# A change to a kernel

A Trainium2 kernel in raw Bass for eight cores. Each change is traced through the code before it is run; then its result is given, and at the end why.

## The inputs

From the reference program:

~~~python
kernel_name = 'mk_seq_postln_d1_jaxref_1024_95b335'
~~~

The reference program's inputs, by name, type and shape, before any split over the cores:

~~~text
L0_attn_x: float32 [2, 8192, 1024]
L0_attn_W_in: float32 [1024, 1024]
L0_attn_b_in: float32 [1024]
L0_attn_log_A: float32 [16, 64]
L0_attn_B_p: float32 [16, 64]
L0_attn_C_p: float32 [16, 64]
L0_attn_W_out: float32 [1024, 1024]
L0_attn_b_out: float32 [1024]
L0_attn_gamma: float32 [1024]
L0_attn_beta: float32 [1024]
L0_ffn_W_fc: float32 [4096, 1024]
L0_ffn_b_fc: float32 [4096]
L0_ffn_A_fc: float32 [16, 1024]
L0_ffn_B_fc: float32 [4096, 16]
L0_ffn_W_proj: float32 [1024, 4096]
L0_ffn_b_proj: float32 [1024]
L0_ffn_A_proj: float32 [16, 4096]
L0_ffn_B_proj: float32 [1024, 16]
~~~

## The kernel

This version passes the check below. Parts that the changes do not touch are left out, as marked.

~~~python
import contextlib
import numpy as np
import ml_dtypes
import concourse.bass as bass
import concourse.mybir as mybir
from concourse.bass_utils import run_bass_kernel_spmd
F32 = mybir.dt.float32
BF16 = mybir.dt.bfloat16
AF = mybir.ActivationFunctionType
ALU = mybir.AluOpType
AX = mybir.AxisListType.X
NCORES = 8
B, S, D = 2, 8192, 1024
TPC = B * S // NCORES
HALO = 512
NCH = D // 128
TT = 512
NT = TPC // TT
NB = TPC // 128
FF = 4096
NFCH = FF // 128
EPS = 1e-5
MAGIC = float(np.float32(1.5 * 2.0 ** 23))
C_BIN, C_LOGA, C_BP, C_CP = 0, 8, 16, 24
FCORD = [2, 6, 3, 7, 0, 4, 1, 5]
GPOS = {q: p for p, q in enumerate(FCORD)}
def gslot(m):
# ... lines 28 to 33 stand in the diff
    dt = lambda n, shp, dty, kind: nc.dram_tensor(n, shp, dty, kind=kind).ap()
    xTt = dt("xTt", [NT + 1, 128, 4096], F32, "ExternalInput")
    xtok = dt("xtok", [NB, 128, D], F32, "ExternalInput")
    winE = dt("winE", [128, 8, D], F32, "ExternalInput")
    woutT = dt("woutT", [128, 8, D], F32, "ExternalInput")
    wfcQ = dt("wfcQ", [8, 128, 4096], F32, "ExternalInput")
    wpjP = dt("wpjP", [8, 128, 4096], F32, "ExternalInput")
    afc4 = dt("afc4", [128, D], F32, "ExternalInput")
    bfc4 = dt("bfc4", [128, 2 * D], F32, "ExternalInput")
    apj4 = dt("apj4", [128, D], F32, "ExternalInput")
    bpj4 = dt("bpj4", [128, 2 * D], F32, "ExternalInput")
    cvec = dt("cvec", [128, 65], F32, "ExternalInput")
    bout = dt("bout", [1, D], F32, "ExternalInput")
    gam = dt("gam", [1, D], F32, "ExternalInput")
    bet = dt("bet", [1, D], F32, "ExternalInput")
    bpj = dt("bpj", [1, D], F32, "ExternalInput")
    identf = dt("identf", [128, 128], F32, "ExternalInput")
    identb = dt("identb", [128, 128], BF16, "ExternalInput")
    onesb = dt("onesb", [128, 128], BF16, "ExternalInput")
    yout = dt("yout", [TPC, D], F32, "ExternalOutput")
    aspill = dt("aspill", [NB, 128, D], F32, "Internal")
    es = contextlib.ExitStack()
    with es:
        sb = lambda n, shp, dty: es.enter_context(nc.sbuf_tensor(n, shp, dty))
        sm = lambda n: es.enter_context(nc.semaphore(n))
        addr = lambda h: nc.lookup_mloc(h).addr
        gat = lambda n, shp, dty, h, off=0: nc.alloc_sbuf_tensor_at(n, shp, dty, offset=addr(h) + off)
        wfc = [sb(f"wfc{i}", [128, 2, 8, 512], BF16) for i in range(4)]
        wpj = [sb(f"wpj{i}", [128, 2, 4, D], BF16) for i in range(4)]
        ybuf = [sb(f"ybuf{i}", [128, NCH, TT], BF16) for i in range(NT)]
        G = sb("G", [128, NFCH, TT], BF16)
        lnr = [sb(f"lnr{i}", [128, D], F32) for i in range(4)]
        srb = sb("srb", [128, 2, TT], F32)
        la = sb("la", [128, 2 * D], BF16)
# ... lines 68 to 74 left out
        smx = sb("smx", [128, 2], F32)
        sscal = sb("sscal", [128, 4], F32)
        carry = sb("carry", [128, 8], F32)
        nhalf = sb("nhalf", [128, 1], F32)
        mag = sb("mag", [128, 1], F32)
        veps = sb("veps", [128, 1], F32)
        st6 = sb("st6", [128, 2, 6], F32)
        mv1 = sb("mv1", [128, NB, 2], F32)
        sum2 = sb("sum2", [128, NB], F32)
        nmu2 = sb("nmu2", [128, NB], F32)
        ssq2 = sb("ssq2", [128, NB], F32)
        mv3 = sb("mv3", [128, NB, 2], F32)
        rs1 = sb("rs1", [128, NB], F32)
        rs2 = sb("rs2", [128, NB], F32)
        nb2 = sb("nb2", [128, NB], F32)
        rs3 = sb("rs3", [128, NB], F32)
        rawq = [gat(f"rawq{q}", [128, 4096], F32, wfc[q]) for q in range(4)]
# ... lines 92 to 99 stand in the diff
              gat("xr2", [128, NCH, TT], BF16, G)]
        gbc = gat("gbc", [128, D], F32, wpj[3])
        bbc = gat("bbc", [128, D], F32, wpj[3], 4096)
        bsp = gat("bsp", [128, D], BF16, wpj[3], 8192)
        idf = gat("idf", [128, 128], F32, wpj[3], 10240)
        onb = gat("onb", [128, 128], BF16, wpj[3], 10752)
# ... lines 106 to 112 stand in the diff
        fb = lambda n: pF[:, 512 * (n % 3):512 * (n % 3) + 512]
        pT = pF[:, 1536:2048].bitcast(BF16)
        pM = [pF[:, 1024:1152], pO[0][:, 0:128]]
        pH = lambda i: pF[:, 1024 * (i % 2):1024 * (i % 2) + 1024]
        opair = lambda *key: pO[O_IDX[key] % 2]
        d_const = sm("d_const")
        d_bout = sm("d_bout")
        d_idb = sm("d_idb")
        d_gb = sm("d_gb")
        d_x = [sm("d_x0"), sm("d_x1"), sm("d_x2")]
        d_win = [sm(f"d_win{i}") for i in range(4)]
        d_wout = sm("d_wout")
        d_lb = sm("d_lb")
# ... lines 126 to 138 stand in the diff
        c_nh = sm("c_nh")
        c_la = sm("c_la")
        f_full = sm("f_full")
        f_free = sm("f_free")
        o_full = sm("o_full")
        o_free = sm("o_free")
        k_full = sm("k_full")
        k_free = sm("k_free")
        h_full = sm("h_full")
        h_free = sm("h_free")
        t_full = sm("t_full")
        t_free = sm("t_free")
        s_scan = sm("s_scan")
        s_carry = sm("s_carry")
        s_yc = sm("s_yc")
        s_amax = sm("s_amax")
        s_mx = sm("s_mx")
        s_mxt = sm("s_mxt")
        s_scal = sm("s_scal")
# ... lines 158 to 164 left out
        l_pw2 = sm("l_pw2")
        l_rs1 = sm("l_rs1")
        l_t = sm("l_t")
        l_mu2 = sm("l_mu2")
        l_sq2 = sm("l_sq2")
        l_rs2 = sm("l_rs2")
        l_zb = sm("l_zb")
        e_a = sm("e_a")
        e_st = sm("e_st")
        e_mv = sm("e_mv")
        e_ve = sm("e_ve")
        e_z = sm("e_z")
        e_rs = sm("e_rs")
        e_out = sm("e_out")
        col = lambda base, c: sv[:, base + c:base + c + 1]
        WG = 8 * (NT + 1)
        fcg = lambda t, p: WG + 32 * t + p
        XSLOT = [1, 0, 2, 1, 0]
        C_BFC, C_HM = 32, 64
        qdst = lambda q: wfc[q % 4][:, q // 4, :, :]
        OCT = {0: (0, 0), 1: (1, 0), 2: (2, 0), 3: (0, 1), 4: (1, 1), 5: (2, 1), 6: (3, 0), 7: (3, 1)}
        pdst = lambda i: wpj[OCT[i // 4][0]][:, OCT[i // 4][1], i % 4, :]
        def praw(i):
# ... lines 188 to 196 stand in the diff
                fold_no[(q, k)] = len(fold_no)
        with nc.Block() as block:
            @block.sync
            def _(q):
                q.dma_start(out=sv[:], in_=cvec).then_inc(d_const, 16)
                q.wait_ge(c_nh, 1)
                for p in (0, 32, 64):
                    q.dma_start(out=lnr[0][p:p + 1, :], in_=bout).then_inc(d_bout, 16)
                q.dma_start(out=idb[:], in_=identb).then_inc(d_idb, 16)
                q.dma_start(out=onb[:], in_=onesb).then_inc(d_idb, 16)
                q.dma_start(out=idf[:], in_=identf).then_inc(d_idb, 16)
                def load_q(n):
                    q.dma_start(out=rawq[n][:], in_=wfcQ[n]).then_inc(d_q[n], 16)
                def load_x(b):
                    if b >= 4:
                        q.wait_ge(d_sp[b % 4], 16 * (b // 4))
                        q.wait_ge(l_zb, b - 3)
                    q.dma_start(out=lnr[b % 4][:], in_=xtok[b]).then_inc(d_xb[b % 4], 16)
                def spill(b):
                    q.wait_ge(o_free, O_IDX[("W", b)] + 1)
                    q.dma_start(out=aspill[b], in_=lnr[b % 4][:]).then_inc(d_sp[b % 4], 16)
                def load_p(n):
                    o, s = PORD[n]
                    if n == 0:
                        q.wait_ge(k_free, fold_no[(6, 7)] + 1)
                    elif n == 1:
                        q.wait_ge(k_free, fold_no[(7, 7)] + 1)
                    elif n == 7:
                        q.wait_ge(o_full, O_IDX[("W", 15)] + 1)
                    else:
# ... lines 227 to 247 stand in the diff
                q.wait_ge(s_carry, WG)
                q.wait_ge(s_yc, 32)
                q.dma_start(out=araw[:], in_=afc4).then_inc(d_la, 16)
                spill(0)
                spill(1)
# ... lines 253 to 306 stand in the diff
                    x = xr[XSLOT[n + 1]]
                    g.dma_start(out=x[:].rearrange("p c n -> p (c n)"), in_=xTt[n + 1]).then_inc(d_x[XSLOT[n + 1]], 16)
                load_tile(-1)
                for i in range(4):
                    g.dma_start(out=win[:, 2 * i:2 * i + 2, :, :].rearrange("p e c n -> p e (c n)"),
                                in_=winE[:, 2 * i:2 * i + 2, :]).then_inc(d_win[i], 16)
                g.memset(nhalf[:], -0.5)
                g.memset(lnr[0][:], 0.0).then_inc(c_nh, 1)
                load_tile(0)
                load_tile(1)
                g.wait_ge(d_bout, 48)
                g.memset(bsp[96:128, :], 0.0)
                g.drain()
                g.tensor_copy(bt[:], lnr[0][:])
                g.drain()
                g.tensor_copy(bsp[0:32, :], lnr[0][0:32, :])
                g.drain()
                g.tensor_tensor(lnr[0][:], lnr[0][:], bt[:], ALU.subtract)
                g.drain()
                g.tensor_copy(bsp[32:64, :], lnr[0][32:64, :])
                g.drain()
                g.tensor_copy(bt[64:96, :], lnr[0][64:96, :])
                g.drain()
                g.tensor_tensor(bsp[64:96, :], lnr[0][64:96, :], bt[64:96, :], ALU.subtract).then_inc(c_bsp, 1)
# ... lines 331 to 353 stand in the diff
                    g.wait_ge(l_pw2, b + 1)
                    g.tensor_tensor(nb2[:, b:b + 1], nmu2[:, b:b + 1], rs2[:, b:b + 1], ALU.mult).then_inc(l_rs2, 1)
                def rstd3(b):
                    g.wait_ge(e_mv, b + 1)
                    if b:
                        g.wait_ge(e_rs, b)
                    else:
                        g.wait_ge(l_pw2, NB)
                    g.tensor_scalar(veps[:], mv3[:, b, 1:2], EPS, None, ALU.add).then_inc(e_ve, 1)
                    g.wait_ge(e_ve, b + 1)
                    g.tensor_tensor(rs3[:, b:b + 1], veps[:], nhalf[:], ALU.pow).then_inc(e_rs, 1)
# ... lines 365 to 376 stand in the diff
                        g.wait_ge(k_full, 64)
# ... lines 378 to 385 stand in the diff
                    g.tensor_tensor(a[:], a[:], bpb[:], ALU.add).then_inc(e_a, 1)
                    if b >= 1:
                        rstd3(b - 1)
                rstd3(NB - 1)
            @block.tensor
            def _(t):
                def w_in(n):
                    xs = xr[XSLOT[n + 1]]
                    t.wait_ge(d_x[XSLOT[n + 1]], 16 if n < 2 else 32)
                    for e in range(NCH):
                        k0 = 8 * (n + 1) + e
                        if n < 0 and e % 2 == 0:
                            t.wait_ge(d_win[e // 2], 16)
                        if k0 >= 3:
                            t.wait_ge(f_free, k0 - 2)
                        for k in range(NCH):
                            mm = t.matmul(fb(k0), win[:, e, k, :], xs[:, k, :],
                                          start=(k == 0), stop=(k == NCH - 1))
                        mm.then_inc(f_full, 1)
                def o_wait(*key):
                    n = O_IDX[key]
# ... lines 407 to 430 stand in the diff
                        t.wait_ge(t_free, b)
                    for c in range(NCH):
                        mm = t.transpose(pT[:, 128 * c:128 * c + 128], zbf[:, b % 2, 128 * c:128 * c + 128], idb[:])
                    mm.then_inc(t_full, 1)
                def maxima(w):
                    t.wait_ge(s_mx, w + 1)
                    if w == 0:
                        t.wait_ge(f_free, WG)
# ... lines 439 to 447 stand in the diff
                        t.matmul(fb(n), la[:, c:c + 128], lb[:, 512 * (q % 4):512 * (q % 4) + 512],
                                 start=True, stop=True).then_inc(k_full, 1)
                def fold_pj(i):
                    if i == 0:
                        t.wait_ge(f_free, fcg(1, 0))
                    if i == 1:
                        t.wait_ge(t_free, NB)
                    if i >= 2:
                        t.wait_ge(h_free, i - 1)
                    for h in range(2):
                        c = D * (i // 16) + 512 * h
                        mm = t.matmul(pH(i)[:, 512 * h:512 * h + 512], la[:, 128 * (i % 16):128 * (i % 16) + 128],
                                      lb[:, c:c + 512], start=True, stop=True)
                    mm.then_inc(h_full, 1)
                def fc(tt, pos):
                    q = FCORD[pos]
                    if tt == 0:
                        t.wait_ge(k_free, 64)
                    if pos == 0:
                        t.wait_ge(t_free, 4 * tt + 4)
                    for mm_ in range(4):
                        n = fcg(tt, 4 * pos + mm_)
                        if tt == 1 and pos == 0 and mm_ < 3:
                            t.wait_ge(h_free, 32)
                        else:
                            t.wait_ge(f_free, n - 2)
                        for k in range(NCH):
                            mm = t.matmul(fb(n), qdst(q)[:, k, 128 * mm_:128 * mm_ + 128], ybuf[tt][:, k, :],
                                          start=(k == 0), stop=(k == NCH - 1))
                        mm.then_inc(f_full, 1)
                def proj_mm(b, h, m, first, last):
                    return t.matmul(opair("R", b)[:, 512 * h:512 * h + 512],
                                    G[:, gslot(m), 128 * (b % 4):128 * (b % 4) + 128],
                                    pdst(m)[:, 512 * h:512 * h + 512], start=first, stop=last)
                def proj(b):
                    o_wait("R", b)
                    for n in range(NFCH):
                        m = 4 * FCORD[n // 4] + n % 4
                        if b % 4 == 0:
                            t.wait_ge(f_free, fcg(b // 4, n + 1))
                        for h in range(2):
                            mm = proj_mm(b, h, m, n == 0, n == NFCH - 1)
                    mm.then_inc(o_full, 1)
                for n in range(-1, NT):
                    w_in(n)
                w_out(0)
                w_out(1)
# ... lines 495 to 522 stand in the diff
                fold_pj(1)
                o_wait("R", 0)
                o_wait("R", 1)
                for m in range(NFCH):
                    t.wait_ge(h_free, m + 1)
                    for b in range(2):
                        for h in range(2):
                            mm = proj_mm(b, h, m, m == 0, m == NFCH - 1)
                        if m == NFCH - 1:
                            mm.then_inc(o_full, 1)
                    if m + 2 < NFCH:
                        fold_pj(m + 2)
                proj(2)
                proj(3)
                for tt in range(1, NT):
                    for p in range(8):
                        fc(tt, p)
# ... lines 540 to 542 left out
            def _(s):
# ... lines 544 to 550 left out
                def evac_u(n):
                    e = n % 8
                    s.wait_ge(f_full, n + 1)
                    if n >= 4:
                        s.wait_ge(s_scan, n - 3)
                    s.activation(ub[:, n % 4, :], fb(n), AF.Identity, bias=cbb[:, e:e + 1],
                                 scale=cb[:, e:e + 1]).then_inc(f_free, 1)
                def y_cast(n):
                    s.wait_ge(s_scan, n + 1)
                    s.activation(ybuf[n // 8 - 1][:, n % 8, :], srb[:, n % 2, :], AF.Identity).then_inc(s_yc, 1)
                def z_square(b):
                    s.wait_ge(l_mu2, b + 1)
                    if b >= 2:
                        s.wait_ge(t_full, b - 1)
                    s.activation(zbf[:, b % 2, :], lnr[b % 4][:], AF.Square, bias=nmu2[:, b:b + 1],
                                 accum_out=ssq2[:, b:b + 1]).then_inc(l_sq2, 1)
                def z_cast(b):
                    s.wait_ge(l_rs2, b + 1)
                    if b >= 2:
                        s.wait_ge(t_full, b - 1)
                    s.activation(zbf[:, b % 2, :], lnr[b % 4][:], AF.Identity, scale=rs2[:, b:b + 1],
                                 bias=nb2[:, b:b + 1]).then_inc(l_zb, 1)
                def z_t(b):
                    s.wait_ge(t_full, b + 1)
                    s.activation(ybuf[b // 4][:, :, 128 * (b % 4):128 * (b % 4) + 128],
                                 pT.rearrange("p (c n) -> p c n", c=NCH), AF.Identity).then_inc(t_free, 1)
                def pass1_fc(q):
                    for j in range(4):
                        v = rawq[q][:, 1024 * j:1024 * j + 1024]
                        s.activation(v, v, AF.Identity, scale=sscal[:, 0:1], bias=mag[:]).then_inc(s_p1, 1)
                def pass1_pj(i):
# ... lines 582 to 591 stand in the diff
                    q = FCORD[p // 4]
                    m = 4 * q + p % 4
                    s.wait_ge(f_full, n + 1)
                    if tt and p == 0:
                        s.wait_ge(o_full, O_IDX[("R", 4 * tt - 1)] + 1)
                    s.activation(G[:, p, :], fb(n), AF.Gelu, bias=col(C_BFC, m),
                                 scale=sscal[:, 1:2]).then_inc(f_free, 1)
                for n in range(WG):
                    evac_u(n)
                    if n - 2 >= 8:
                        y_cast(n - 2)
                y_cast(WG - 2)
                y_cast(WG - 1)
# ... lines 605 to 645 stand in the diff
                        gelu(tt, p)
            @block.vector
            def _(v):
                v.memset(mag[:], MAGIC)
                v.wait_ge(d_const, 16)
                v.tensor_tensor(cb[:], sv[:, C_CP:C_CP + 8], sv[:, C_BP:C_BP + 8], ALU.mult).then_inc(c_cb, 1)
                v.wait_ge(c_cb, 1)
                v.tensor_tensor(cbb[:], cb[:], sv[:, C_BIN:C_BIN + 8], ALU.mult).then_inc(c_cb, 1)
                v.wait_ge(c_dec, 1)
                def scan(n):
                    e = n % 8
                    v.wait_ge(f_free, n + 1)
                    if n >= 10:
                        v.wait_ge(s_yc, n - 9)
                    if n >= 2:
                        v.wait_ge(s_carry, n - 1)
                    v.tensor_tensor_scan(srb[:, n % 2, :], decay[:, e:e + 1].broadcast_to([128, TT]),
                                         ub[:, n % 4, :], carry[:, e:e + 1] if n >= 8 else 0.0,
                                         ALU.mult, ALU.add).then_inc(s_scan, 1)
                def keep(n):
                    e = n % 8
                    v.wait_ge(s_scan, n + 1)
                    if n < 8:
                        v.tensor_tensor(carry[:, e:e + 1], srb[:, n % 2, TT - 1:TT], col(C_HM, 0),
                                        ALU.mult).then_inc(s_carry, 1)
                    else:
                        v.tensor_copy(carry[:, e:e + 1], srb[:, n % 2, TT - 1:TT]).then_inc(s_carry, 1)
                def amax_q(q, h):
                    if h == 0:
                        v.wait_ge(d_q[q], 16)
                    v.tensor_reduce(samax[:, 2 * q + h:2 * q + h + 1], rawq[q][:, 2048 * h:2048 * h + 2048], AX,
                                    ALU.max, apply_absolute_value=True).then_inc(s_amax, 1)
                def amax_p(n, h):
# ... lines 679 to 681 left out
                    v.tensor_reduce(samax[:, 16 + 2 * o + h:17 + 2 * o + h],
                                    rawp[s][:, 2 * h:2 * h + 2, :], mybir.AxisListType.XY,
# ... lines 684 to 687 left out
                def scales(w):
# ... lines 689 to 695 left out
                    v.tensor_single_scalar(sscal[:, 2 * w:2 * w + 1], sscal[:, 2 * w:2 * w + 1], 127.0,
                                           ALU.mult).then_inc(s_scal, 1)
                    v.wait_ge(s_scal, w + 1)
# ... lines 699 to 702 left out
                    if w == 0:
                        v.wait_ge(c_la, 1)
                        for g in range(2):
                            v.tensor_scalar(la[32 * g:32 * g + 32, D * g:D * g + D], araw[32 * g:32 * g + 32, :],
                                            r[32 * g:32 * g + 32, :], 2.0, ALU.mult, op1=ALU.mult
                                            ).then_inc(s_la, 1)
                    else:
                        for g in range(2):
                            v.tensor_scalar(la[0:64, D * g:D * g + D], araw[64 * g:64 * g + 64, :],
                                            r[64 * g:64 * g + 64, :], 2.0, ALU.mult, op1=ALU.mult
                                            ).then_inc(s_la, 1)
                def fold_fc(n):
                    q, k = FCORD[n // 8], n % 8
                    v.wait_ge(s_p1, n // 2 + 1)
                    v.wait_ge(k_full, n + 1)
                    if k:
                        v.wait_ge(k_free, fold_no[(q, k // 2)] + 1)
                    v.scalar_tensor_tensor(qdst(q)[:, k, :], rawq[q][:, 512 * k:512 * k + 512], MAGIC, fb(n),
                                           ALU.subtract, ALU.add).then_inc(k_free, 1)
                def fold_pj(i):
                    v.wait_ge(s_p1, 32 + i + 1)
                    v.wait_ge(h_full, i + 1)
                    if i:
                        v.wait_ge(h_free, i)
                    v.scalar_tensor_tensor(pdst(i), praw(i), MAGIC, pH(i), ALU.subtract,
                                           ALU.add).then_inc(h_free, 1)
# ... lines 729 to 735 left out
                def ln_stat1(b):
                    v.wait_ge(o_full, O_IDX[("W", b)] + 1)
                    stats(opair("W", b), st6, mv1, b, l_st1, l_mv1, b)
                def ln_gamma(b):
                    po = opair("W", b)
# ... lines 741 to 743 left out
                    v.scalar_tensor_tensor(po[:], po[:], mv1[:, b, 0:1], gbc[:], ALU.subtract,
                                           ALU.mult).then_inc(l_t, 1)
                def ln_add(b):
                    a = lnr[b % 4]
                    v.wait_ge(l_t, b + 1)
                    v.wait_ge(l_rs1, b + 1)
                    v.wait_ge(l_xb, b + 1)
                    v.scalar_tensor_tensor(a[:], opair("W", b)[:], rs1[:, b:b + 1], a[:], ALU.mult,
                                           ALU.add, accum_out=sum2[:, b:b + 1]).then_inc(o_free, 1)
                def ln_stat2(b):
                    v.wait_ge(o_free, O_IDX[("W", b)] + 1)
                    v.tensor_single_scalar(nmu2[:, b:b + 1], sum2[:, b:b + 1], -1.0 / D, ALU.mult).then_inc(l_mu2, 1)
                def ln(b):
                    ln_stat1(b)
                    ln_gamma(b)
                    ln_add(b)
# ... lines 760 to 766 stand in the diff
                                           ALU.add).then_inc(o_free, 1)
                    v.wait_ge(o_free, n + 1)
                    if b == 0:
                        v.wait_ge(l_mv1, NB)
                    stats(a, st6, mv3, b, e_st, e_mv, b)
                    v.wait_ge(e_rs, b + 1)
                    v.tensor_scalar(a[:], a[:], mv3[:, b, 0:1], rs3[:, b:b + 1], ALU.subtract,
                                    op1=ALU.mult).then_inc(e_out, 1)
                for n in range(WG):
# ... lines 776 to 797 stand in the diff
                    ln_gamma(b)
                    for k in range(4, 8):
                        fold_fc(n + k)
                    ln_add(b)
                    for k in range(8, 12):
                        fold_fc(n + k)
                    ln_stat2(b)
# ... lines 805 to 811 stand in the diff
                    ln_add(b)
                    ln_stat2(b)
                    ln_stat1(b + 1)
                    amax_p(p, 1)
# ... lines 816 to 821 stand in the diff
                amax_all(1)
                scales(1)
                for i in range(NFCH):
                    fold_pj(i)
                for b in range(NB):
                    final(b)
    return nc
def make_inputs_for_core(core, arrs):
    (x, w_in, b_in, log_a, b_p, c_p, w_out, b_out, gamma, beta,
     w_fc, b_fc, a_fc, b_fcm, w_proj, b_proj, a_proj, b_projm) = arrs
    b = core // 4
    t0 = (core % 4) * TPC
    if t0 == 0:
        xh = np.zeros((HALO, D), np.float32)
        hm = np.zeros((128, 1), np.float32)
    else:
# ... lines 838 to 840 left out
    xall = np.concatenate([xh, xs], axis=0).reshape(NT + 1, TT, NCH, 128)
    c = np.ascontiguousarray
    def packcols(*vecs):
        return c(np.concatenate([v.reshape(NCH, 128).T for v in vecs], axis=1))
# ... lines 845 to 848 left out
    return {
        "xTt": c(xall.transpose(0, 3, 2, 1).reshape(NT + 1, 128, 4096)),
        "xtok": c(xs.reshape(NB, 128, D)),
        "winE": c(w_in.reshape(8, 128, NCH, 128).transpose(3, 0, 2, 1).reshape(128, 8, D)),
        "woutT": c(w_out.T.reshape(8, 128, D).transpose(1, 0, 2)),
        "wfcQ": c(w_fc.reshape(8, 512, NCH, 128).transpose(0, 3, 2, 1).reshape(8, 128, 4096)),
# ... lines 855 to 863 left out
        "bet": c(beta.reshape(1, D)), "bpj": c(b_proj.reshape(1, D)),
# ... lines 865 to 868 left out
def kernel(L0_attn_x, L0_attn_W_in, L0_attn_b_in, L0_attn_log_A, L0_attn_B_p,
# ... lines 870 to 881 left out
    for c in range(NCORES):
        bidx = c // 4
        t0 = (c % 4) * TPC
        out[bidx, t0:t0 + TPC, :] = np.asarray(res.results[c]["yout"])
    return out
~~~

## The check

Each version is built for the chip and then run in the instruction-level simulator with its race detector on. The run must end, and the outputs must be finite and agree with the reference within bounds. A version can fail by a data race, a semaphore race, a deadlock, NaN or inf, wrong values, a read of memory that it has not written, or a refusal by the build. The simulator fills memory that was never written with NaN and refuses most reads of bytes that still belong to an earlier tile.

## Change 1, to the kernel above

~~~diff
--- before.py
+++ after.py
@@ -28,6 +28,8 @@
     return 4 * GPOS[m // 4] + m % 4
 O_IDX = {("W", b): b for b in range(NB)}
 O_IDX.update({("R", b): NB + b for b in range(NB)})
+PLACES = [0, 1, 2, 3, 4, 5, 6, 7, 0, 1, 2, 3, 4, 5, 6, 7, 2, 3, 4, 5]
+AGAIN = {12 + n: (s, PLACES[:n].count(s)) for n, s in enumerate(PLACES)}
 PORD = [(7, 0), (6, 2), (5, 0), (4, 2), (3, 0), (2, 2), (0, 0), (1, 1)]
 def build_nc():
     nc = bass.Bass("TRN2", target_bir_lowering=False, dynamic_dma_scratch_size=2048)
@@ -92,8 +94,8 @@
         rawq += [gat("rawq4", [128, 4096], F32, G), gat("rawq5", [128, 4096], F32, G, 16384)]
         rawq += [gat("rawq6", [128, 4096], F32, wpj[0]), gat("rawq7", [128, 4096], F32, wpj[2])]
         rawp = [gat(f"rawp{s}", [128, 4, D], F32, wpj[s]) for s in range(4)]
-        rre = [gat("rre0", [128, D], F32, ybuf[0]), gat("rre1", [128, D], F32, ybuf[0], 4096),
-               gat("rre2", [128, D], F32, srb)]
+        rre = [gat(f"rre{i}", [128, D], F32, wpj[3], 4096 * i) for i in range(4)]
+        rre += [gat("rre4", [128, D], F32, ybuf[0]), gat("rre5", [128, D], F32, srb), lnr[2], lnr[3]]
         win = gat("win", [128, 8, NCH, 128], BF16, wpj[0])
         wout = gat("wout", [128, NCH, D], BF16, wpj[1])
         xr = [gat("xr0", [128, NCH, TT], BF16, wpj[2]), gat("xr1", [128, NCH, TT], BF16, wpj[2], 8192),
@@ -106,7 +108,7 @@
         ub = gat("ub", [128, 4, TT], BF16, la)
         zbf = gat("zbf", [128, 2, D], BF16, wpj[3], 12288)
         araw = gat("araw", [128, D], F32, srb)
-        bpb = lnr[3]
+        bpb = gat("bpb", [128, D], F32, ybuf[0], 4096)
         bt = gat("bt", [128, D], BF16, lnr[1])
         pF = es.enter_context(nc.psum_tensor("pF", [128, 2048], F32))
         pO = [es.enter_context(nc.psum_tensor(f"pO{i}", [128, D], F32)) for i in range(2)]
@@ -126,13 +128,12 @@
         d_la = sm("d_la")
         d_q = [sm(f"d_q{i}") for i in range(8)]
         d_p = [sm(f"d_p{i}") for i in range(8)]
-        d_rs = [sm(f"d_rs{i}") for i in range(4)]
-        d_re = [sm(f"d_re{i}") for i in range(3)]
+        d_re = [sm(f"d_re{i}") for i in range(8)]
         d_xb = [sm(f"d_xb{i}") for i in range(4)]
         d_sp = [sm(f"d_sp{i}") for i in range(4)]
         d_bp = sm("d_bp")
-        d_a = [sm(f"d_a{i}") for i in range(3)]
-        d_out = [sm(f"d_out{i}") for i in range(3)]
+        d_a = [sm(f"d_a{i}") for i in range(4)]
+        d_out = [sm(f"d_out{i}") for i in range(4)]
         c_bsp = sm("c_bsp")
         c_dec = sm("c_dec")
         c_cb = sm("c_cb")
@@ -188,9 +189,8 @@
             o = i // 4
             if o < 3:
                 return rawp[o][:, i % 4, :]
-            if o < 6:
-                return rawp[3][:, i % 4, :]
-            return rre[(i - 24) % 3][:]
+            return rre[AGAIN[i][0]][:]
+        HALVES = [11, 14, 17, 20, 22, 25, 27, 30, 34, 37]
         fold_no = {}
         for q in FCORD:
             for k in range(NCH):
@@ -227,21 +227,27 @@
                         q.wait_ge(s_amax, 16 + 2 * (n - 1))
                     q.dma_start(out=rawp[s][:].rearrange("p c n -> p (c n)"), in_=wpjP[o]).then_inc(d_p[o], 16)
                 def load_again(i):
+                    place, nth = AGAIN[i]
+                    if nth:
+                        before = max(c for c in AGAIN if c < i and AGAIN[c][0] == place)
+                        q.wait_ge(h_free, before + 1)
                     q.dma_start(out=praw(i), in_=wpjP[i // 4][:, (i % 4) * D:(i % 4 + 1) * D]
-                                ).then_inc(d_rs[i % 4] if i < 24 else d_re[(i - 24) % 3], 16)
+                                ).then_inc(d_re[place], 16)
+                def load_a(b):
+                    q.dma_start(out=lnr[b % 4][:], in_=aspill[b]).then_inc(d_a[b % 4], 16)
                 q.wait_ge(d_win[3], 16)
                 load_q(0)
                 load_q(1)
                 load_q(2)
+                load_q(3)
+                load_q(5)
+                q.wait_ge(f_full, 24)
+                load_q(4)
                 q.dma_start(out=gbc[:], in_=gam.broadcast_to([128, D])).then_inc(d_gb, 16)
                 q.dma_start(out=bbc[:], in_=bet.broadcast_to([128, D])).then_inc(d_gb, 16)
-                load_q(3)
                 q.wait_ge(c_bsp, 1)
                 for b in range(4):
                     load_x(b)
-                load_q(5)
-                q.wait_ge(f_full, 24)
-                load_q(4)
                 q.wait_ge(f_full, WG)
                 load_q(6)
                 load_q(7)
@@ -253,54 +259,62 @@
                 load_x(4)
                 spill(2)
                 load_x(5)
-                spill(3)
-                load_x(6)
                 q.wait_ge(s_la, 2)
                 q.dma_start(out=araw[:], in_=apj4).then_inc(d_la, 16)
                 for i in range(4):
-                    spill(4 + i)
+                    spill(3 + i)
                     if i < 2:
                         load_p(i)
-                    load_x(7 + i)
+                    load_x(6 + i)
                 for i in range(4):
+                    spill(7 + 2 * i)
+                    if i < 3:
+                        load_x(10 + 2 * i)
                     spill(8 + 2 * i)
                     if i < 3:
                         load_x(11 + 2 * i)
-                    spill(9 + 2 * i)
-                    if i < 2:
-                        load_x(12 + 2 * i)
                     load_p(2 + i)
                 load_p(6)
                 load_p(7)
-                q.wait_ge(t_full, NB)
-                q.wait_ge(l_sq2, NB)
-                for i in (12, 13, 15):
-                    load_again(i)
+                for b in range(2):
+                    q.wait_ge(d_sp[b], 16 * 4)
+                    q.wait_ge(l_zb, NB - 3 + b)
+                    load_a(b)
+                q.wait_ge(d_sp[2], 16 * 4)
+                q.wait_ge(l_zb, NB - 1)
+                load_again(18)
+                spill(15)
                 q.wait_ge(d_sp[3], 16 * 4)
                 q.wait_ge(l_zb, NB)
-                q.dma_start(out=bpb[:], in_=bpj.broadcast_to([128, D])).then_inc(d_bp, 16)
-                for b in range(3):
-                    q.wait_ge(d_sp[b], 16 * 4)
-                    q.dma_start(out=lnr[b][:], in_=aspill[b]).then_inc(d_a[b], 16)
+                load_again(19)
+                load_again(12)
+                load_again(13)
+                q.wait_ge(t_full, NB)
+                load_again(15)
                 q.wait_ge(s_la, 4)
                 load_again(14)
+                load_again(17)
                 q.wait_ge(f_full, fcg(1, 0))
-                for i in range(24, 27):
+                load_again(16)
+                q.dma_start(out=bpb[:], in_=bpj.broadcast_to([128, D])).then_inc(d_bp, 16)
+                for i in range(20, 28):
                     load_again(i)
-                for i in range(16, 24):
-                    q.wait_ge(h_free, i - 3)
-                    load_again(i)
-                for i in range(27, 32):
-                    q.wait_ge(h_free, i - 2)
-                    load_again(i)
+                q.wait_ge(h_free, 27)
+                load_a(2)
+                load_again(28)
+                load_again(29)
+                q.wait_ge(h_free, 28)
+                load_a(3)
+                load_again(30)
+                load_again(31)
                 for b in range(NB):
                     q.wait_ge(e_out, b + 1)
-                    q.dma_start(out=yout[128 * b:128 * b + 128, :], in_=lnr[b % 3][:]).then_inc(d_out[b % 3], 16)
-                    if b + 3 < NB:
-                        q.wait_ge(d_out[b % 3], 16 * (b // 3 + 1))
-                        q.dma_start(out=lnr[b % 3][:], in_=aspill[b + 3]).then_inc(d_a[b % 3], 16)
-                for s in range(3):
-                    q.wait_ge(d_out[s], 16 * len(range(s, NB, 3)))
+                    q.dma_start(out=yout[128 * b:128 * b + 128, :], in_=lnr[b % 4][:]).then_inc(d_out[b % 4], 16)
+                    if b >= 1 and b + 3 < NB:
+                        q.wait_ge(d_out[(b - 1) % 4], 16 * ((b - 1) // 4 + 1))
+                        load_a(b + 3)
+                for s in range(4):
+                    q.wait_ge(d_out[s], 16 * (NB // 4))
             @block.gpsimd
             def _(g):
                 def load_tile(n):
@@ -331,23 +345,23 @@
                 g.drain()
                 g.wait_ge(f_full, 8)
                 load_tile(2)
-                g.dma_start(out=wout[:], in_=woutT).then_inc(d_wout, 16)
                 g.wait_ge(f_full, 16)
                 load_tile(3)
+                g.dma_start(out=wout[:], in_=woutT).then_inc(d_wout, 16)
                 g.dma_start(out=lb[:], in_=bfc4).then_inc(d_lb, 16)
                 def add_beta(b):
                     g.wait_ge(d_xb[b % 4], 16 * (b // 4 + 1))
                     g.tensor_tensor(lnr[b % 4][:], lnr[b % 4][:], bbc[:], ALU.add).then_inc(l_xb, 1)
                 def rstd1(b):
                     g.wait_ge(l_mv1, b + 1)
-                    if b:
-                        g.wait_ge(l_pw2, b)
+                    if b >= 2:
+                        g.wait_ge(l_pw2, b - 1)
                     g.tensor_scalar(veps[:], mv1[:, b, 1:2], EPS, None, ALU.add).then_inc(l_ve1, 1)
                     g.wait_ge(l_ve1, b + 1)
                     g.tensor_tensor(rs1[:, b:b + 1], veps[:], nhalf[:], ALU.pow).then_inc(l_rs1, 1)
                 def rstd2(b):
                     g.wait_ge(l_sq2, b + 1)
-                    g.wait_ge(l_rs1, b + 1)
+                    g.wait_ge(l_rs1, min(b + 2, NB))
                     g.tensor_scalar(veps[:], ssq2[:, b:b + 1], 1.0 / D, EPS, ALU.mult, op1=ALU.add).then_inc(l_ve2, 1)
                     g.wait_ge(l_ve2, b + 1)
                     g.tensor_tensor(rs2[:, b:b + 1], veps[:], nhalf[:], ALU.pow).then_inc(l_pw2, 1)
@@ -365,12 +379,13 @@
                 g.wait_ge(d_gb, 32)
                 for b in range(4):
                     add_beta(b)
+                g.wait_ge(s_scan, WG)
+                g.memset(la[:], 0.0).then_inc(c_la, 1)
+                rstd1(0)
                 for b in range(NB):
-                    rstd1(b)
+                    if b + 1 < NB:
+                        rstd1(b + 1)
                     rstd2(b)
-                    if b == 0:
-                        g.wait_ge(s_scan, WG)
-                        g.memset(la[:], 0.0).then_inc(c_la, 1)
                     if 1 <= b and b + 3 < NB:
                         add_beta(b + 3)
                     if b == 9:
@@ -378,8 +393,8 @@
                         g.dma_start(out=lb[:], in_=bpj4).then_inc(d_lb, 16)
                 g.wait_ge(d_bp, 16)
                 for b in range(NB):
-                    a = lnr[b % 3]
-                    g.wait_ge(d_a[b % 3], 16 * (b // 3 + 1))
+                    a = lnr[b % 4]
+                    g.wait_ge(d_a[b % 4], 16 * (b // 4 + 1))
                     g.tensor_scalar(a[:], a[:], rs2[:, b:b + 1], nb2[:, b:b + 1], ALU.mult,
                                     op1=ALU.add).then_inc(e_z, 1)
                     g.wait_ge(e_z, b + 1)
@@ -407,24 +422,26 @@
                     if n >= 2:
                         t.wait_ge(o_free, n - 1)
                     return pO[n % 2]
-                def w_out(b):
+                def w_half(b, h):
                     if b % 4 == 0:
                         t.wait_ge(s_yc, 8 * (b // 4) + 8)
                     if b == 0:
                         t.wait_ge(d_wout, 16)
                         t.wait_ge(c_bsp, 1)
                         t.wait_ge(d_idb, 48)
-                    po = o_wait("W", b)
-                    for h in range(2):
-                        t.matmul(po[:, 512 * h:512 * h + 512], onb[:], bsp[:, 512 * h:512 * h + 512],
-                                 start=True, stop=False)
+                    po = o_wait("W", b) if h == 0 else opair("W", b)
+                    t.matmul(po[:, 512 * h:512 * h + 512], onb[:], bsp[:, 512 * h:512 * h + 512],
+                             start=True, stop=False)
                     for e in range(NCH):
-                        for h in range(2):
-                            mm = t.matmul(po[:, 512 * h:512 * h + 512],
-                                          ybuf[b // 4][:, e, 128 * (b % 4):128 * (b % 4) + 128],
-                                          wout[:, e, 512 * h:512 * h + 512],
-                                          start=False, stop=(e == NCH - 1))
-                    mm.then_inc(o_full, 1)
+                        mm = t.matmul(po[:, 512 * h:512 * h + 512],
+                                      ybuf[b // 4][:, e, 128 * (b % 4):128 * (b % 4) + 128],
+                                      wout[:, e, 512 * h:512 * h + 512],
+                                      start=False, stop=(e == NCH - 1))
+                    if h:
+                        mm.then_inc(o_full, 1)
+                def w_out(b):
+                    w_half(b, 0)
+                    w_half(b, 1)
                 def trans(b):
                     t.wait_ge(l_zb, b + 1)
                     if b:
@@ -439,9 +456,9 @@
                     else:
                         t.wait_ge(o_free, O_IDX[("W", NB - 1)] + 1)
                     t.transpose(pM[w], smx[:, w:w + 1].broadcast_to([128, 128]), idf[:]).then_inc(s_mxt, 1)
-                def fold_fc(q):
-                    for k in range(NCH):
-                        n = fold_no[(q, k)]
+                def fold_fc(n0, n1):
+                    for n in range(n0, n1):
+                        q, k = FCORD[n // 8], n % 8
                         if n >= 3:
                             t.wait_ge(k_free, n - 2)
                         c = D * (q // 4) + 128 * k
@@ -495,28 +512,34 @@
                 w_out(2)
                 trans(0)
                 w_out(3)
+                maxima(0)
                 trans(1)
-                maxima(0)
                 w_out(4)
-                trans(2)
                 t.wait_ge(s_la, 2)
                 t.wait_ge(d_lb, 16)
                 for i in range(4):
-                    w_out(5 + i)
-                    fold_fc(FCORD[2 * i])
-                    fold_fc(FCORD[2 * i + 1])
-                    trans(3 + i)
-                for p in range(8):
+                    n = 16 * i
+                    fold_fc(n, n + 4)
+                    w_half(5 + i, 0)
+                    fold_fc(n + 4, n + 8)
+                    w_half(5 + i, 1)
+                    fold_fc(n + 8, n + 12)
+                    trans(2 + i)
+                    fold_fc(n + 12, n + 16)
+                for p in range(7):
                     fc(0, p)
+                    trans(6 + 2 * p if p == 0 else 5 + 2 * p)
+                    if p < 4:
+                        w_out(9 + 2 * p)
                     if 1 <= p < 5:
                         trans(6 + 2 * p)
-                    if p < 4:
-                        w_out(9 + 2 * p)
-                    if p < 5:
-                        trans(7 + 2 * p)
                     if p < 3:
                         w_out(10 + 2 * p)
+                    if p == 5:
+                        break
+                fc(0, 6)
                 maxima(1)
+                fc(0, 7)
                 t.wait_ge(s_la, 4)
                 t.wait_ge(d_lb, 32)
                 fold_pj(0)
@@ -582,10 +605,9 @@
                     o = i // 4
                     if o < 3:
                         s.wait_ge(d_p[o], 16)
-                    elif o < 6:
-                        s.wait_ge(d_rs[i % 4], 16 * (o - 2))
                     else:
-                        s.wait_ge(d_re[(i - 24) % 3], 16 * ((i - 24) // 3 + 1))
+                        place, nth = AGAIN[i]
+                        s.wait_ge(d_re[place], 16 * (nth + 1))
                     s.activation(praw(i), praw(i), AF.Identity, scale=sscal[:, 2:3], bias=mag[:]).then_inc(s_p1, 1)
                 def gelu(tt, p):
                     n = fcg(tt, p)
@@ -605,41 +627,46 @@
                 z_square(0)
                 z_cast(0)
                 z_square(1)
+                z_t(0)
                 z_cast(1)
-                z_t(0)
                 z_square(2)
+                z_t(1)
                 z_cast(2)
-                z_t(1)
-                z_square(3)
-                z_cast(3)
-                z_t(2)
                 s.wait_ge(s_scal, 1)
                 pass1_fc(FCORD[0])
                 pass1_fc(FCORD[1])
                 for i in range(4):
                     if i < 3:
                         pass1_fc(FCORD[2 * i + 2])
-                    z_square(4 + i)
+                    z_t(2 + i)
+                    z_square(3 + i)
                     if i < 3:
                         pass1_fc(FCORD[2 * i + 3])
-                    z_cast(4 + i)
-                    z_t(3 + i)
+                    z_cast(3 + i)
                 for p in range(8):
+                    first = 6 if p == 0 else 5 + 2 * p
                     for k in range(4):
                         gelu(0, 4 * p + k)
+                        if p == 7:
+                            pass1_pj(k)
                         if 1 <= p < 5 and k == 0:
+                            z_square(6 + 2 * p)
+                        if 1 <= p < 6 and k == 1:
+                            z_cast(first)
+                        if 1 <= p < 5 and k == 3:
+                            z_t(first)
                             z_cast(6 + 2 * p)
-                            z_square(7 + 2 * p)
-                        if 1 <= p < 5 and k == 2:
-                            z_cast(7 + 2 * p)
+                    if p == 0:
+                        z_t(6)
                     if 1 <= p < 5:
                         z_t(6 + 2 * p)
+                    if p == 5:
+                        z_t(15)
                     if p < 5:
-                        z_t(7 + 2 * p)
-                    if p < 4:
-                        z_square(8 + 2 * p)
-                s.wait_ge(s_scal, 2)
-                for i in range(NFCH):
+                        z_square(7 + 2 * p)
+                    if p == 6:
+                        s.wait_ge(s_scal, 2)
+                for i in range(4, NFCH):
                     pass1_pj(i)
                 for tt in range(1, NT):
                     for p in range(32):
@@ -760,7 +787,7 @@
                     ln_stat2(b)
                 def final(b):
                     n = O_IDX[("R", b)]
-                    a = lnr[b % 3]
+                    a = lnr[b % 4]
                     v.wait_ge(o_full, n + 1)
                     v.wait_ge(e_a, b + 1)
                     v.scalar_tensor_tensor(a[:], pO[n % 2][:], sscal[:, 3:4], a[:], ALU.mult,
@@ -776,22 +803,23 @@
                     scan(n)
                     if n:
                         keep(n - 1)
-                    if n >= 8 and n % 8 in (2, 4, 6):
-                        i = 3 * (n // 8 - 1) + (n % 8) // 2 - 1
-                        amax_q([0, 1, 2, 3, 5, 4][i // 2], i % 2)
+                    if n in HALVES:
+                        i = HALVES.index(n)
+                        amax_q([0, 1, 2, 3, 5][i // 2], i % 2)
                 keep(WG - 1)
                 ln(0)
+                amax_q(4, 0)
+                amax_q(4, 1)
                 ln(1)
                 amax_q(6, 0)
                 amax_q(6, 1)
-                ln(2)
                 amax_q(7, 0)
                 amax_q(7, 1)
                 amax_all(0)
-                ln(3)
+                ln(2)
                 scales(0)
                 for i in range(4):
-                    b, n = 4 + i, 16 * i
+                    b, n = 3 + i, 16 * i
                     ln_stat1(b)
                     for k in range(4):
                         fold_fc(n + k)
@@ -805,7 +833,7 @@
                     for k in range(12, 16):
                         fold_fc(n + k)
                 for p in range(4):
-                    b = 8 + 2 * p
+                    b = 7 + 2 * p
                     ln_stat1(b)
                     amax_p(p, 0)
                     ln_gamma(b)
@@ -816,6 +844,7 @@
                     ln_gamma(b + 1)
                     ln_add(b + 1)
                     ln_stat2(b + 1)
+                ln(15)
                 for n in range(4, 8):
                     amax_p(n, 0)
                     amax_p(n, 1)
~~~

### Trace

1. The diff, in order.
 - `PLACES`/`AGAIN`: eight reload places for octet rows i = 12..31.
 - `rre`: four 4096-byte slices of `wpj[3]`, then `ybuf[0]`, `srb`, `lnr[2]`, `lnr[3]`. `bpb` moves to `ybuf[0]` at byte 4096.
 - Semaphores: `d_rs` goes, `d_re` has 8, `d_a` and `d_out` have 4. `praw` follows `AGAIN`; `HALVES` is new.
 - sync queue: load order, spill/load_x phase shifted by one block, reloads, a four-deep output ring.
 - gpsimd: `wout` after tile 3, `la` memset earlier, `rstd1` runs one block ahead of `rstd2`, ring of 4.
 - tensor: `w_half(b, h)`, `fold_fc(n0, n1)`, new interleave of folds, `w_half`, `trans`, `maxima`.
 - scalar: `z_*` and `pass1_pj` interleave.
 - vector: `amax_q` timing, `ln(2)` before `scales(0)`, fold loop with `b = 3 + i`, then `b = 7 + 2 * p`, then `ln(15)`.

2. Reload places. Rows 12..19 take places 0..7, rows 20..27 take 0..7 again, rows 28..31 take 2, 3, 4, 5. Is a place overwritten before its row is folded? `q.wait_ge(h_free, before + 1)`: row 20 waits 13 (row 12 folded), row 28 waits 23 (row 22), row 31 waits 26 (row 25 in place 5). The scalar wait is `16 * (nth + 1)` on that place's own semaphore, matching one increment of 16 per load. Closed.

3. Does a fold output hit a live raw row? `OCT` puts octets 6 and 7 in `wpj[3]`: `pdst(24)` is bytes 0..2047 (place 0, whose last row is 20, already folded). `pdst(28)` is bytes 8192..10239, the lower half of its own raw row in place 2. It writes element j at 2j while reading 4j, and fp32 raw data with a PSUM input keeps the instruction out of the two-port modes, for which the Trainium skill's VectorE page requires SBUF. `pdst(29)` then takes the upper half, which fold 28 has consumed; `v.wait_ge(h_free, i)` orders the two.

4. `lnr[2]` and `lnr[3]` as places 6 and 7. Row 18 enters after `d_sp[2]` reaches 64 (spill 14 landed) and `l_zb` 15 (`z_cast(14)` done). Row 26 is folded at `h_free` 27, which `load_a(2)` awaits; row 27 at 28, awaited by `load_a(3)`. Blocks 0 and 1 reload under the same kind of waits. `bpb` goes into `ybuf[0]` after `f_full` `fcg(1, 0)`, so after the last fc read of `ybuf[0]`.

5. `veps` reuse. `rstd1(1)` drops its `l_pw2` wait; can it overwrite `veps` while the pow of `rstd1(0)` reads it? `rstd1(1)` waits `l_mv1` 2, raised by `ln_stat1(1)`. On the vector queue that follows `ln_add(0)`, which has `v.wait_ge(l_rs1, b + 1)`, that is, the pow. For b >= 2, `l_pw2 >= b - 1` covers `rstd2(b - 2)`, and `rstd2(b)` waits `l_rs1` `min(b + 2, NB)`. The chain holds.

6. Start-up of the new pipeline. `rstd2(b)` now needs `ln_stat1(b + 1)`. Tensor runs `w_out(2)`, `trans(0)`, `w_out(3)`, `maxima(0)`, `trans(1)`, `w_out(4)`. `trans(0)` needs `l_zb` 1, hence `l_rs1` 2, hence `ln_stat1(1)`, hence `w_out(1)`, issued. `trans(1)` needs `ln_stat1(2)` from `ln(2)`, after `amax_all(0)`; `load_q(6)` and `load_q(7)` only need `f_full` WG. `w_out(4)` waits `o_free` 3, given by `ln(2)`. `scales(0)` needs `maxima(0)`, `c_la` and `araw`, all reachable. On scalar, `z_cast(2)` needs `ln_stat1(3)`, the first entry of the vector fold loop. So every engine reaches its fold loop.

7. First trip of the fold loop, i = 0. Tensor: `fold_fc(n, n + 4)` issues folds 0..3, raising `k_full` to 4. Next is `w_half(5 + i, 0)` with b = 5, h = 0: `po = o_wait("W", b) if h == 0 else opair("W", b)`. `O_IDX[("W", 5)]` is 5, and `t.wait_ge(o_free, n - 1)` asks `o_free >= 4`. Only after that wait does `fold_fc(n + 4, n + 8)` issue folds 4..7.

8. Who gives `o_free` 4? Its increments are in `ln_add` and `final`. The vector has run `ln(0)`, `ln(1)`, `ln(2)`, so `o_free` is 3. In the loop `b, n = 3 + i, 16 * i` gives b = 3, and the order is `ln_stat1(3)`, folds 0..3, `ln_gamma(3)`, `for k in range(4, 8): fold_fc(n + k)`, and only then `ln_add(3)`, the fourth increment.

9. Does vector `fold_fc(4)` get past its waits? It has `v.wait_ge(k_full, n + 1)`, that is, `k_full >= 5`. `k_full` is raised only by the tensor engine's fold matmuls, one each, and the fifth sits behind the `o_free >= 4` wait. Could the tensor engine reach it early? The Trainium skill's TensorE page says only LDWEIGHTS is pulled ahead; MATMULs stay in program order, and the wait blocks the queue. Vector is an in-order queue too, so `ln_add(3)` cannot pass fold 4. Tensor waits on vector for `o_free` 4; vector waits on tensor for `k_full` 5. The cycle involves no timing.

10. Does the old version have the same shape? There `ln(3)` ran before `scales(0)`, so `o_free` was 4 on entry and `w_out(5)` passed; the shift from `4 + i` to `3 + i` removed that credit.

11. Remaining places. `trans` in the fc loop issues 6, then 7..15 with no gap, and fc positions 0..5, 6, 7 all appear once. The output ring waits `d_out` of block b - 1 before `load_a(b + 3)`, and the final count of 64 per slot is right. Nothing there fails earlier than step 9.

12. Weighing. The cycle in steps 7 to 9 is met on every schedule, in the first fold trip, and all its lines are printed. No earlier race was found. The forecast is that the run stops with tensor at `o_free >= 4` and vector at `k_full >= 5`.

Verdict before the run: it deadlocks (chance of passing: 3 in 100).

### Result

The version deadlocked.

~~~text
DeadlockException: Deadlock detected!
simulate(): machine quiescent with 5 timeline(s) still parked — deadlock:
  Core 0: DVE waits for PE, PE waits for DVE.
  Core 0: DVE is stuck at I-5124 (EventSemaphore, just before kernel.py:747): k_full (Sem164) is 4 and must be >= 5. PE I-1219 (Matmult, kernel.py:465) would add 1, but comes 11 instructions after I-1208, where PE is stuck; 59 more instructions would add to it.
  Core 0: PE is stuck at I-1208 (EventSemaphore, just before kernel.py:433): o_free (Sem163) is 3 and must be >= 4. DVE I-5142 (TensorScalarPtr, kernel.py:778) would add 1, but comes 18 instructions after I-5124, where DVE is stuck; 28 more instructions would add to it.
  Core 0: SP is stuck at I-122 (EventSemaphore, just before kernel.py:217): o_free (Sem163) is 3 and must be >= 4. DVE I-5142 (TensorScalarPtr, kernel.py:778) would add 1, but comes 18 instructions after I-5124, where DVE is stuck; 28 more instructions would add to it.
  Core 0: PL is stuck at I-390 (EventSemaphore, just before kernel.py:359): l_mv1 (Sem181) is 4 and must be >= 5. DVE I-5181 (BNStatsAggregate, kernel.py:762) would add 1, but comes 57 instructions after I-5124, where DVE is stuck; 11 more instructions would add to it.
  Core 0: ACT is stuck at I-4334 (EventSemaphore, just before kernel.py:598): t_full (Sem168) is 2 and must be >= 3. PE I-1252 (Matmult, kernel.py:450) would add 1, but comes 44 instructions after I-1208, where PE is stuck; 13 more instructions would add to it.
~~~

## Trying a fix

Steps 7 to 9 found this fault: PE is parked with `o_free` 3 of 4 and DVE with `k_full` 4 of 5. Folds 4 to 7 must be issued before `w_half(5 + i, 0)`, because `ln_add(3 + i)` follows the eighth fold on DVE.

~~~diff
--- before.py
+++ after.py
@@ -520,9 +520,8 @@
                 for i in range(4):
                     n = 16 * i
-                    fold_fc(n, n + 4)
+                    fold_fc(n, n + 8)
                     w_half(5 + i, 0)
-                    fold_fc(n + 4, n + 8)
+                    fold_fc(n + 8, n + 12)
                     w_half(5 + i, 1)
-                    fold_fc(n + 8, n + 12)
                     trans(2 + i)
                     fold_fc(n + 12, n + 16)
~~~

Eight folds precede the wait for `o_free` 4 + i, so DVE can reach `ln_add(3 + i)` in each of the four trips. The halves stay interleaved and every fold is still issued once. `trans(2 + i)` needs only `z_cast(2 + i)`, and the waits of the fc phase recount without a cycle. The remaining risk is a race in the reloads or the output ring that the deadlock hid. Chance of passing: 85 in 100.

The patched version passed the check.

The run confirms that the cycle is gone and that nothing it hid fails this check; the patched version was not run on a chip. The patch cures the fault and adds no wait. One sentence of the try leaves out a wait: `trans(2 + i)` also waits for `t_free` 2 + i, which `z_t(1 + i)` gives; the scalar queue holds that ahead of `z_cast(2 + i)`, so no cycle comes from it. It gives up one split, since folds 4 to 7 no longer have half an output product before them. "must be issued before" holds only for this vector order: moving `ln_add(b)` ahead of folds 4 to 7 would be another place to mend, not tried.

## Why change 1 failed

The deciding rule is in the code and in the Trainium skill's pages: vector work is strict FIFO, and matmuls stay in program order (TensorE page), while a set of waits that cannot be satisfied hangs the kernel (page on debugging hangs). A chip would therefore hang too (not run). Before the change, `ln(3)` ran ahead of `scales(0)`, so the bank pair was freed without any fold.

The trace in hindsight. Steps 7 to 9 decided it and hold, and step 10 rightly names the lost lead of one block. The failing run also bears out step 6, since the vector and tensor engines both stopped inside their fold loops. The reload, `veps` and output-ring checks in steps 2 to 5 and 11 lie partly past that stop; the patched version ran through those lines and passed, which agrees with them under this check.

To carry over. When a change delays one engine's freeing step, or moves the other engine's work around the wait for it, count for the first trip, and again for a later one, which increments each wait needs and whether the producer sits behind a wait of the other queue.
